# A change to a kernel

A Trainium2 kernel in Tile for eight cores. Each change is traced through the code before it is run; then its result is given, and at the end why.

## The inputs

From the reference program:

~~~python
kernel_name = 'mk_flamingo_gated_d1_seqx_r4_c2dca7'
~~~

The reference program's inputs, by name, type and shape, before any split over the cores:

~~~text
x: bfloat16 [32, 256, 256]
ctx_768: bfloat16 [32, 77, 192]
g_xattn: bfloat16 [1]
g_ffn: bfloat16 [1]
L0_xattn_Wq: bfloat16 [256, 512]
L0_xattn_Wk: bfloat16 [192, 512]
L0_xattn_Wv: bfloat16 [192, 512]
L0_xattn_Wout: bfloat16 [512, 256]
L0_xattn_bout: bfloat16 [256]
L0_ffn_Wg: bfloat16 [16, 256]
L0_ffn_W1: bfloat16 [16, 256, 256]
L0_ffn_W2: bfloat16 [16, 128, 256]
L0_ffn_Ws1: bfloat16 [256, 512]
L0_ffn_Ws2: bfloat16 [256, 256]
~~~

## The kernel

This version passes the check below.

~~~python
import concourse.bass as bass
from concourse import mybir
from concourse.libnrt import (
    PhysicalAddress,
    get_dma_mask_from_physical,
    logical_to_physical_core_id,
)
BF = mybir.dt.bfloat16
F32 = mybir.dt.float32
U32 = mybir.dt.uint32
ACT = mybir.ActivationFunctionType
ALU = mybir.AluOpType
AX = mybir.AxisListType
ET = mybir.EngineType
MESH = ("core_a", "core_b", "hbm")
def input_shard_spec():
    return {"x": (MESH, None, None), "ctx_768": (MESH, None, None)}
SEM = 0.17
def walk(t, chain, free, marks, keep=False):
    free = dict(free)
    ready = None
    for eng, cost in chain:
        if eng == "W":
            t = max(t, marks[cost])
        elif eng == "S":
            if keep:
                marks[cost] = t
        elif eng == "R":
            ready = t - SEM
        else:
            t = max(t, free[eng]) + cost
            free[eng] = t
            t += SEM
    return t, free, t if ready is None else ready
def run(tasks, t0, banks, slack):
    free = {e: t0 for e in "PAVGD"}
    done = {}
    marks = {}
    ring = [t0] * banks
    ready, step = {}, {}
    live = list(tasks)
    while live:
        cands = []
        for name, gen, deps in live:
            if any(d.lstrip("~") not in done for d in deps):
                continue
            if name not in step:
                step[name] = next(gen, None)
            if step[name] is None:
                continue
            nb, chain, _ = step[name]
            r = max([t0, ready.get(name, 0.0)] + [done[d] for d in deps if d[0] != "~"] + ring[:nb])
            cands.append((name, r, nb, chain))
        best = None
        for i, (name, r, nb, chain) in enumerate(cands):
            head = next(e for e, _ in chain if e not in "WSR")
            start = max([r, free[head]] + [marks[c] for e, c in chain[:1] if e == "W"])
            end, after, _ = walk(r, chain, free, marks)
            ok = True
            for _, hr, hn, hc in cands[:i]:
                if walk(hr, hc, after, marks)[0] > walk(hr, hc, free, marks)[0] + slack[name[0] in "hme"]:
                    ok = False
                    break
            if ok and (best is None or start < best[0] - 1e-6):
                best = (start, name, r, chain, nb)
        _, name, r, chain, nb = best
        end, free, ready[name] = walk(r, chain, free, marks, True)
        step[name][2]()
        ring = sorted(ring[nb:] + [end] * nb)
        gen = next(g for n, g, _ in live if n == name)
        step[name] = next(gen, None)
        if step[name] is None:
            done[name] = end
            live = [t for t in live if t[0] != name]
def kernel(tc, ins, outs):
    nc = tc.nc
    x, ctx = ins["x"], ins["ctx_768"]
    out = outs[0]
    B, S, D, M, C, E, H = 4, 256, 256, 77, 192, 16, 128
    NT = 8
    RG = [list(range(8))]
    with (
        tc.sbuf_pool(name="const", bufs=1) as cp,
        tc.sbuf_pool(name="act", bufs=1) as ap_,
        tc.sbuf_pool(name="work", bufs=2) as wp,
    ):
        xs = ap_.tile([128, NT, D], BF, name="xs")
        ctxs = ap_.tile([M, B, C], BF, name="ctxs")
        recv = ap_.tile([128, 8, NT, D], BF, name="recv")
        ob = ap_.tile([128, NT, D], BF, name="ob")
        wq = cp.tile([128, 2, 512], BF, name="wq")
        wk = cp.tile([128, 2, 512], BF, name="wk")
        wv = cp.tile([128, 2, 512], BF, name="wv")
        wo = cp.tile([128, 4, D], BF, name="wo")
        bo = cp.tile([128, D], BF, name="bo")
        gx = cp.tile([128, 1], BF, name="gx")
        gf = cp.tile([128, 1], BF, name="gf")
        wg = cp.tile([E, D], BF, name="wg")
        w1 = cp.tile([128, E, 2, 256], BF, name="w1")
        w2 = cp.tile([128, E, D], BF, name="w2")
        ws1 = cp.tile([128, 2, 512], BF, name="ws1")
        ws2 = cp.tile([128, 2, D], BF, name="ws2")
        xv = x.rearrange("b (t p) d -> p (b t) d", p=128)
        def load_x(b):
            nc.sync.dma_start(out=xs[:, 2 * b : 2 * b + 2, :], in_=xv[:, 2 * b : 2 * b + 2, :])
        def load_kv(eng, w, n):
            eng.dma_start(out=w[:, 0, :], in_=ins[n][0:128, :])
            eng.dma_start(out=w[0:64, 1, :], in_=ins[n][128:192, :])
        warm = cp.tile([128, 1], F32, name="warm")
        nc.vector.memset(warm[:], 0.0)
        zero = cp.tile([128, 512], BF, name="zero")
        nc.vector.memset(zero[:], 0.0)
        load_x(0)
        nc.scalar.dma_start(out=ctxs[:], in_=ctx.rearrange("b m c -> m b c"))
        nc.scalar.activation(warm[:], warm[:], ACT.Exp)
        load_kv(nc.sync, wk, "L0_xattn_Wk")
        nc.scalar.dma_start(out=wq[:], in_=ins["L0_xattn_Wq"].rearrange("(k p) n -> p k n", p=128))
        for b in range(1, B):
            load_x(b)
        load_kv(nc.sync, wv, "L0_xattn_Wv")
        nc.sync.dma_start(out=gx[:], in_=ins["g_xattn"][None, :].to_broadcast([128, 1]))
        nc.sync.dma_start(out=gf[:], in_=ins["g_ffn"][None, :].to_broadcast([128, 1]))
        nc.sync.dma_start(out=bo[:], in_=ins["L0_xattn_bout"][None, :].to_broadcast([128, D]))
        nc.sync.dma_start(out=wg[:], in_=ins["L0_ffn_Wg"][:, :])
        nc.sync.dma_start(out=wo[:], in_=ins["L0_xattn_Wout"].rearrange("(k p) n -> p k n", p=128))
        nc.sync.dma_start(out=ws1[:], in_=ins["L0_ffn_Ws1"].rearrange("(k p) n -> p k n", p=128))
        nc.sync.dma_start(out=ws2[:], in_=ins["L0_ffn_Ws2"].rearrange("(k p) n -> p k n", p=128))
        for q in range(4):
            es = slice(4 * q, 4 * q + 4)
            nc.sync.dma_start(out=w1[:, es], in_=ins["L0_ffn_W1"][es].rearrange("e (k p) n -> p e k n", p=128))
            nc.sync.dma_start(out=w2[:, es], in_=ins["L0_ffn_W2"][es].rearrange("e p n -> p e n"))
        xnT = ap_.tile([128, 2, NT * 128], BF, name="xnT")
        xn2T = ap_.tile([128, 2, NT * 128], BF, name="xn2T")
        ctxT = ap_.tile([128, 2, B * M], BF, name="ctxT")
        kT = ap_.tile([128, 4, B * M], BF, name="kT")
        vs = ap_.tile([M, B, 8, 65], BF, name="vs")
        cwb = ap_.tile([128, B, E, 256], BF, name="cwb")
        lg = ap_.tile([128, NT, E], F32, name="lg")
        mx = ap_.tile([128, NT, 8], F32, name="mx")
        mi = ap_.tile([128, NT, 8], U32, name="mi")
        negms = [ap_.tile([128, 2, 128], BF, name=f"negm{b}") for b in range(B)]
        qT = ap_.tile([128, 4, NT * 128], BF, name="qT")
        wgT = ap_.tile([128, 2, E], F32, name="wgT")
        cwT = ap_.tile([E, NT * 128], BF, name="cwT")
        ident = cp.tile([128, 128], BF, name="ident")
        identf = cp.tile([128, 128], F32, name="identf")
        sel = cp.tile([128, 4, M], BF, name="sel")
        bt = cp.tile([128, D], F32, name="bt")
        xb = ap_.tile([128, NT, D], F32, name="xb")
        mhalf = cp.tile([128, 2], F32, name="mhalf")
        iota = cp.tile([128, E], F32, name="iota")
        tgx = cp.tile([128, 1], F32, name="tgx")
        tgf = cp.tile([128, 1], F32, name="tgf")
        nc.vector.memset(ident[:], 1.0)
        nc.vector.memset(mhalf[:], -0.5)
        nc.gpsimd.affine_select(
            out=ident[:], in_=ident[:], pattern=[[-1, 128]], compare_op=ALU.is_equal,
            fill=0.0, base=0, channel_multiplier=1,
        )
        nc.vector.memset(sel[:], 1.0)
        for t in negms:
            nc.vector.memset(t[:], 0.0)
        nc.vector.memset(vs[:, :, :, 64:65], 1.0)
        def late_consts():
            for r in (slice(0, 64), slice(64, 128)):
                nc.gpsimd.affine_select(
                    out=sel[r], in_=sel[r], pattern=[[-1, 4], [0, M]], compare_op=ALU.is_equal,
                    fill=0.0, base=0, channel_multiplier=1,
                )
            nc.gpsimd.tensor_copy(identf[:], ident[:])
            nc.gpsimd.iota(iota[:], pattern=[[1, E]], base=0, channel_multiplier=0,
                           allow_small_or_imprecise_dtypes=True)
        dram = nc.dram_tensor("cw_scratch", [B, E, 256], BF)
        with (
            tc.collective(replica_groups=RG, shared_outs=[recv[:]], sems=B + 1) as cc,
            tc.psum_pool(name="ps", bufs=1) as pp,
        ):
            def bank(shape, dt, name):
                return pp.tile(shape, dt, tag="mm", bufs=6, name=name)
            def stats(src, t0, n, tag):
                st = wp.tile([128, n, 6], F32, tag="st" + tag, bufs=4)
                mv = wp.tile([128, n, 2], F32, tag="mv" + tag, bufs=4)
                rs = wp.tile([128, n], F32, tag="rs" + tag, bufs=4)
                for i in range(n):
                    nc.vector.bn_stats(st[:, i, :], src[:, t0 + i, :])
                for i in range(n):
                    nc.vector.bn_aggr(mv[:, i, :], st[:, i, :])
                nc.vector.tensor_scalar(rs[:], mv[:, :, 1], 1e-5, None, ALU.add)
                nc.gpsimd.tensor_tensor(rs[:], rs[:], mhalf[:, 0:n], ALU.pow)
                return mv, rs
            xns, pTs, oTs, onss, xfs, cws, zs, pend = {}, {}, {}, {}, {}, {}, {}, {}
            def norms(b):
                loc = {}
                def f0():
                    loc["mv"], loc["rs"] = stats(xs, 2 * b, 2, "a")
                yield 0, [("V", 0.9), ("G", 0.7)], f0
                def f1():
                    mv, rs = loc["mv"], loc["rs"]
                    xn = wp.tile([128, 2, D], BF, tag="xn", bufs=4)
                    for i in range(2):
                        nc.vector.tensor_scalar(xn[:, i, :], xs[:, 2 * b + i, :], mv[:, i, 0:1], rs[:, i : i + 1], ALU.subtract, ALU.mult)
                    xns[b] = xn
                yield 0, [("V", 0.52)], f1
            def gates():
                def f():
                    nc.scalar.activation(tgx[:], gx[:], ACT.Tanh)
                    nc.scalar.activation(tgf[:], gf[:], ACT.Tanh)
                    nc.gpsimd.tensor_scalar(bt[:], bo[:], tgx[:], None, ALU.mult)
                yield 0, [("A", 0.2), ("G", 1.0)], f
                for t in range(NT):
                    def f(t=t):
                        nc.gpsimd.tensor_tensor(xb[:, t, :], xs[:, t, :], bt[:], ALU.add)
                    yield 0, [("G", 0.65)], f
            def context():
                for b in range(B):
                    def f(b=b):
                        tp = bank([128, 2, 128], BF, "tpc")
                        nc.tensor.transpose(tp[:, 0, 0:M], ctxs[:, b, 0:128], ident[0:M, 0:M])
                        nc.tensor.transpose(tp[0:64, 1, 0:M], ctxs[:, b, 128:192], ident[0:M, 0:M])
                        nc.scalar.copy(ctxT[:, 0, b * M : (b + 1) * M], tp[:, 0, 0:M])
                        nc.scalar.copy(ctxT[0:64, 1, b * M : (b + 1) * M], tp[0:64, 1, 0:M])
                    yield 1, [("P", 0.3), ("R", 0), ("A", 0.25)], f
                for c in range(4):
                    def f(c=c):
                        ps = bank([128, 512], F32, "psk")
                        nc.tensor.matmul(ps[:, 0 : B * M], lhsT=wk[:, 0, c * 128 : (c + 1) * 128], rhs=ctxT[:, 0, :], start=True, stop=False)
                        nc.tensor.matmul(ps[:, 0 : B * M], lhsT=wk[0:64, 1, c * 128 : (c + 1) * 128], rhs=ctxT[0:64, 1, :], start=False, stop=True)
                        nc.scalar.activation(kT[:, c, :], ps[:, 0 : B * M], ACT.Copy, scale=0.125)
                    yield 1, [("P", 0.43), ("R", 0), ("A", 0.31)], f
            def values(b):
                def f():
                    ps = bank([128, 512], F32, "psv")
                    nc.tensor.matmul(ps[0:M, :], lhsT=ctxT[:, 0, b * M : (b + 1) * M], rhs=wv[:, 0, :], start=True, stop=False)
                    nc.tensor.matmul(ps[0:M, :], lhsT=ctxT[0:64, 1, b * M : (b + 1) * M], rhs=wv[0:64, 1, :], start=False, stop=True)
                    nc.scalar.copy(vs[:, b, :, 0:64], ps[0:M, :].rearrange("p (h d) -> p h d", d=64))
                yield 1, [("P", 0.65), ("A", 0.48)], f
            def gate_weights():
                def f():
                    tpg = bank([128, 2, 128], BF, "tpg")
                    for k in range(2):
                        nc.tensor.transpose(tpg[:, k, 0:E], wg[:, k * 128 : (k + 1) * 128], ident[0:E, 0:E])
                    nc.scalar.copy(wgT[:], tpg[:, :, 0:E])
                yield 1, [("P", 0.2), ("A", 0.1)], f
            def queries(b):
                tok = slice(b * 256, (b + 1) * 256)
                def f():
                    xn = xns[b]
                    tp = bank([128, 2, 256], BF, "tpx")
                    for i in range(2):
                        for k in range(2):
                            nc.tensor.transpose(tp[:, k, i * 128 : (i + 1) * 128], xn[:, i, k * 128 : (k + 1) * 128], ident[:])
                    nc.scalar.copy(xnT[:, :, tok], tp[:])
                yield 1, [("P", 0.3), ("A", 0.48)], f
                for c2 in range(2):
                    def f(c2=c2):
                        ps = bank([128, 2, 256], F32, "psq")
                        for j in range(2):
                            c = 2 * c2 + j
                            for k in range(2):
                                nc.tensor.matmul(ps[:, j, :], lhsT=wq[:, k, c * 128 : (c + 1) * 128], rhs=xnT[:, k, tok], start=(k == 0), stop=(k == 1))
                        (nc.scalar.copy, nc.vector.tensor_copy)[c2](qT[:, 2 * c2 : 2 * c2 + 2, tok], ps[:])
                    yield 1, [("P", 0.53)] + [("R", 0)] * (c2 == 0) + [("AV"[c2], 0.55), ("S", f"q{b}{c2}")], f
            def scores(b):
                tok = slice(b * 256, (b + 1) * 256)
                cm = slice(b * M, (b + 1) * M)
                negm = negms[b]
                for i in range(2):
                    def f(i=i):
                        tt = slice(b * 256 + i * 128, b * 256 + (i + 1) * 128)
                        pss = [bank([128, 512], F32, f"psd{hp}") for hp in range(2)]
                        for c in range(4):
                            for hp in range(2):
                                r = slice(64 * hp, 64 * hp + 64)
                                nc.tensor.matmul(pss[hp][:, c * M : (c + 1) * M], lhsT=qT[r, c, tt], rhs=kT[r, c, cm], start=True, stop=True)
                        for hp in range(2):
                            nc.vector.tensor_reduce(
                                negm[:, i, 64 * hp : 64 * hp + 4],
                                pss[hp][:, 0 : 4 * M].rearrange("p (c m) -> p c m", m=M),
                                axis=AX.X, op=ALU.max, negate=True,
                            )
                    yield 2, ([("W", f"q{b}0")] if i == 0 else []) + [("P", 0.22)] + [("R", 0)] * (i == 0) + [("V", 0.8)], f
                nm = {}
                def f():
                    tpm = bank([128, 2, 128], BF, "tpm")
                    for i in range(2):
                        nc.tensor.transpose(tpm[:, i, :], negm[:, i, :], ident[:])
                    nm[0] = wp.tile([128, 256], BF, tag="nmT", bufs=4, name="nmT")
                    nc.vector.tensor_copy(nm[0][:], tpm[:].rearrange("p a b -> p (a b)"))
                yield 1, [("P", 0.14), ("V", 0.2)], f
                for c2 in range(2):
                    def f(c2=c2):
                        if c2 == 0:
                            pTs[b] = wp.tile([M, 2, 4, 256], BF, tag="pT", bufs=4, name="pT")
                        pT, nmT = pTs[b], nm[0]
                        sts = [bank([128, 2, 256], F32, f"sT{hp}") for hp in range(2)]
                        for j in range(2):
                            c = 2 * c2 + j
                            for hp in range(2):
                                r = slice(64 * hp, 64 * hp + 64)
                                nc.tensor.matmul(sts[hp][0:M, j, :], lhsT=kT[r, c, cm], rhs=qT[r, c, tok], start=True, stop=False)
                            for hp in range(2):
                                r = slice(64 * hp, 64 * hp + 64)
                                nc.tensor.matmul(sts[hp][0:M, j, :], lhsT=sel[r, c, :], rhs=nmT[r, :], start=False, stop=True)
                        for hp in range(2):
                            nc.scalar.activation(pT[:, hp, 2 * c2 : 2 * c2 + 2, :], sts[hp][0:M], ACT.Exp)
                    yield 2, [("P", 0.55)] + [("R", 0)] * (c2 == 0) + [("A", 0.98)], f
            def attend(b):
                tok = slice(b * 256, (b + 1) * 256)
                for i in range(2):
                    def f(i=i):
                        if i == 0:
                            oTs[b] = wp.tile([128, 4, 256], BF, tag="oT", bufs=4, name="oT")
                            onss[b] = []
                        pT = pTs[b]
                        it = slice(i * 128, (i + 1) * 128)
                        on = wp.tile([128, 4, 2, 64], BF, tag="on", bufs=4, name="on")
                        pos = []
                        for hp in range(2):
                            po = bank([128, 4, 65], F32, f"po{hp}")
                            for c in range(4):
                                nc.tensor.matmul(po[:, c, :], lhsT=pT[:, hp, c, it], rhs=vs[:, b, 2 * c + hp, :], start=True, stop=True)
                            pos.append(po)
                        rcs = []
                        for hp in range(2):
                            rc = wp.tile([128, 4, 1], F32, tag="rc", bufs=4)
                            nc.vector.reciprocal(rc[:], pos[hp][:, :, 64:65])
                            rcs.append(rc)
                        for hp in range(2):
                            nc.vector.tensor_tensor(on[:, :, hp, :], pos[hp][:, :, 0:64], rcs[hp][:].to_broadcast([128, 4, 64]), ALU.mult)
                        onss[b].append(on)
                    yield 2, [("P", 0.27)] + [("R", 0)] * (i == 0) + [("V", 1.0)], f
                for i in range(2):
                    def f(i=i):
                        it = slice(i * 128, (i + 1) * 128)
                        tpo = bank([128, 4, 128], BF, "tpo")
                        for c in range(4):
                            nc.tensor.transpose(tpo[:, c, :], onss[b][i][:, c, :, :].rearrange("p a d -> p (a d)"), ident[:])
                        nc.scalar.copy(oTs[b][:, :, it], tpo[:])
                    yield 1, [("P", 0.27)] + [("R", 0)] * (i == 0) + [("A", 0.48)], f
                loc = {}
                def f():
                    ys = bank([128, 2, 256], F32, "psy")
                    for i in range(2):
                        it = slice(i * 128, (i + 1) * 128)
                        for c in range(4):
                            nc.tensor.matmul(ys[:, i, :], lhsT=oTs[b][:, c, it], rhs=wo[:, c, :], start=(c == 0), stop=(c == 3))
                    for i in range(2):
                        nc.vector.scalar_tensor_tensor(
                            xb[:, 2 * b + i, :], ys[:, i, :], tgx[:], xb[:, 2 * b + i, :], ALU.mult, ALU.add)
                    loc["mv"], loc["rs"] = stats(xb, 2 * b, 2, "b")
                yield 1, [("P", 1.1), ("V", 1.95), ("G", 0.7)], f
                def f():
                    mv, rs = loc["mv"], loc["rs"]
                    xn2 = wp.tile([128, 2, D], F32, tag="xn2", bufs=2)
                    for i in range(2):
                        nc.vector.tensor_scalar(xn2[:, i, :], xb[:, 2 * b + i, :], mv[:, i, 0:1], rs[:, i : i + 1], ALU.subtract, ALU.mult)
                    loc["xn2"] = xn2
                yield 0, [("V", 0.65)], f
                def f():
                    xn2 = loc["xn2"]
                    tp = bank([128, 2, 256], F32, "tpy")
                    for i in range(2):
                        for k in range(2):
                            nc.tensor.transpose(tp[:, k, i * 128 : (i + 1) * 128], xn2[:, i, k * 128 : (k + 1) * 128], identf[:])
                    xf = wp.tile([128, 2, 256], F32, tag="xf", bufs=2)
                    nc.scalar.copy(xf[:], tp[:])
                    nc.gpsimd.tensor_copy(xn2T[:, :, tok], xf[:])
                    xfs[b] = xf
                yield 1, [("P", 0.6), ("A", 0.48)], f
            def route(b):
                tok = slice(b * 256, (b + 1) * 256)
                t2 = slice(2 * b, 2 * b + 2)
                bc = [128, 2, E]
                loc = {}
                def f():
                    xf = xfs[b]
                    ps = bank([128, 2, E], F32, "psr")
                    for i in range(2):
                        for k in range(2):
                            nc.tensor.matmul(ps[:, i, :], lhsT=xf[:, k, i * 128 : (i + 1) * 128], rhs=wgT[:, k, :], start=(k == 0), stop=(k == 1))
                    nc.vector.tensor_copy(lg[:, t2, :], ps[:])
                    for i in range(2 * b, 2 * b + 2):
                        nc.vector.max(mx[:, i, :], lg[:, i, :])
                    ex = wp.tile(bc, F32, tag="ex")
                    nc.vector.tensor_tensor(ex[:], lg[:, t2, :], mx[:, t2, 0:1].to_broadcast(bc), ALU.subtract)
                    nc.scalar.activation(ex[:], ex[:], ACT.Tanh, scale=0.5)
                    for i in range(2 * b, 2 * b + 2):
                        nc.vector.max_index(mi[:, i, :], mx[:, i, :], lg[:, i, :])
                    mf = wp.tile([128, 2, 2], F32, tag="mf")
                    nc.vector.tensor_copy(mf[:], mi[:, t2, 0:2])
                    loc["ex"], loc["mf"] = ex, mf
                yield 1, [("P", 1.05), ("V", 1.1)], f
                def f():
                    ex, mf = loc["ex"], loc["mf"]
                    e1 = wp.tile(bc, F32, tag="e1")
                    sm = wp.tile([128, 2, 1], F32, tag="sm")
                    m0 = wp.tile(bc, F32, tag="m0")
                    m1 = wp.tile(bc, F32, tag="m1")
                    cw = wp.tile(bc, BF, tag="cw")
                    io = iota[:, None, :].to_broadcast(bc)
                    nc.vector.tensor_scalar(e1[:], ex[:], -1.0, 1.0, ALU.mult, ALU.add)
                    nc.vector.tensor_tensor(m0[:], io, mf[:, :, 0:1].to_broadcast(bc), ALU.is_equal)
                    nc.vector.reciprocal(e1[:], e1[:])
                    nc.vector.tensor_tensor(m1[:], io, mf[:, :, 1:2].to_broadcast(bc), ALU.is_equal)
                    nc.vector.scalar_tensor_tensor(ex[:], ex[:], 1.0, e1[:], ALU.add, ALU.mult)
                    nc.vector.tensor_tensor(m0[:], m0[:], m1[:], ALU.add)
                    nc.vector.tensor_reduce(sm[:], ex[:], axis=AX.X, op=ALU.add)
                    nc.vector.tensor_tensor(m0[:], m0[:], ex[:], ALU.mult)
                    nc.vector.reciprocal(sm[:], sm[:])
                    nc.vector.tensor_tensor(cw[:], m0[:], sm[:].to_broadcast(bc), ALU.mult)
                    cws[b] = cw
                yield 0, [("V", 1.5)], f
                def f():
                    tpw = bank([128, 2, 128], BF, "tpw")
                    for i in range(2):
                        nc.tensor.transpose(tpw[0:E, i, :], cws[b][:, i, :], ident[:])
                    nc.vector.tensor_copy(cwT[:, tok], tpw[0:E].rearrange("p a b -> p (a b)"))
                    nc.sync.dma_start(out=dram[b], in_=cwT[:, tok])
                    for es in (slice(0, 4), slice(4, 8), slice(8, 16)):
                        nc.sync.dma_start(
                            out=cwb[:, b, es, :], in_=dram[b, es][None].to_broadcast([128, es.stop - es.start, 256]))
                yield 1, [("P", 0.2), ("V", 0.2)], f
            def down(b, last):
                hh, wds, first = pend[b].pop(0)
                z = zs[b]
                for i in range(2):
                    for j in range(2):
                        nc.tensor.matmul(
                            z[:, i, :], lhsT=hh[:, j, i * 128 : (i + 1) * 128], rhs=wds[j],
                            start=(first and j == 0 and i == 0), stop=(last and j == 1), skip_group_check=True,
                        )
            def gate_up(b, u):
                tk = slice(b * 256, (b + 1) * 256)
                es = [E, E + 1] if u == 0 else [2 * u - 2, 2 * u - 1]
                loc = {}
                def gu(ps, off):
                    for j, e in enumerate(es):
                        for k in range(2):
                            if e < E:
                                w = w1[:, e, k, off * 128 : off * 128 + 128]
                            else:
                                w = ws1[:, k, off * 256 + j * 128 : off * 256 + j * 128 + 128]
                            nc.tensor.matmul(ps[:, j, :], lhsT=w, rhs=xn2T[:, k, tk], start=(k == 0), stop=(k == 1))
                def f():
                    pg = bank([128, 2, 256], F32, "g")
                    gu(pg, 1)
                    sg = wp.tile([128, 2, 256], BF, tag="sg", bufs=4)
                    nc.scalar.activation(sg[:], pg[:], ACT.Silu)
                    loc["sg"] = sg
                yield 1, [("P", 0.53), ("R", 0), ("A", 0.48), ("S", f"g{b}")], f
                def f():
                    pu = bank([128, 2, 256], F32, "u")
                    gu(pu, 0)
                    sg = loc["sg"]
                    hh = wp.tile([128, 2, 256], BF, tag="hh", bufs=4)
                    if u > 0:
                        sc = wp.tile([128, 2, 256], BF, tag="sc", bufs=4)
                        nc.gpsimd.tensor_tensor(sc[:], sg[:], cwb[:, b, es[0] : es[0] + 2, :], ALU.mult)
                        nc.vector.tensor_tensor(hh[:], pu[:], sc[:], ALU.mult)
                    else:
                        nc.vector.tensor_tensor(hh[:], pu[:], sg[:], ALU.mult)
                    loc["hh"] = hh
                if u > 0:
                    yield 1, [("P", 0.53), ("R", 0), ("W", f"g{b}"), ("W", f"c{b}"), ("G", 1.1), ("V", 0.62), ("S", f"h{b}{u}")], f
                else:
                    yield 1, [("P", 0.53), ("R", 0), ("W", f"g{b}"), ("V", 0.6), ("S", f"h{b}{u}")], f
                def f():
                    wds = [w2[:, e, :] if e < E else ws2[:, j, :] for j, e in enumerate(es)]
                    pend.setdefault(b, []).append((loc["hh"], wds, u == 0))
                    if u > 1:
                        down(b, False)
                if u > 1:
                    yield 0, [("W", f"h{b}{u-2}"), ("P", 0.53), ("R", 0)], f
                else:
                    f()
            def shared(b):
                zs[b] = pp.tile([128, 2, D], F32, tag="z", bufs=2, name="z")
                yield from gate_up(b, 0)
            def moe(b):
                for u in range(1, 9):
                    yield from gate_up(b, u)
            def ending(b):
                if b + 1 < B:
                    yield from shared(b + 1)
                yield 0, [("W", f"h{b}7"), ("P", 0.53), ("R", 0)], lambda: down(b, False)
                yield 0, [("W", f"h{b}8"), ("P", 0.53)], lambda: down(b, True)
                yield 0, [("V", 0.8)], lambda: finish(b)
            ov = out.rearrange("(r b) (t p) d -> r p (b t) d", r=8, p=128)
            def finish(b):
                pieces = [(2 * b, 2, b)] if b < B - 1 else [(2 * b, 1, b), (2 * b + 1, 1, b + 1)]
                z = zs[b]
                for t0, nt, sem in pieces:
                    for t in range(t0, t0 + nt):
                        nc.vector.scalar_tensor_tensor(
                            ob[:, t, :], z[:, t - 2 * b, :], tgf[:], xb[:, t, :], ALU.mult, ALU.add)
                    send(slice(t0, t0 + nt), sem)
            def send(ts, n):
                for arm in tc.SwitchCoreId([ET.Pool, ET.SP], n=128):
                    me = arm.logical % 8
                    base = arm.logical - me
                    if me == 0:
                        if n == 0:
                            cc.wait_entry_barrier(synchronizes=[recv[:]])
                        total = 0
                        for r in range(1, 8):
                            src = logical_to_physical_core_id(base + r, arm.node_id_4, trn_type="TRN2")
                            total += bin(get_dma_mask_from_physical(src, arm.pa.phys)).count("1")
                        cc.wait_inc(cc.sems[n], total, acquire=[recv[:, :, ts, :]])
                        nc.sync.dma_start(out=ov[0, :, ts, :], in_=ob[:, ts, :])
                        for t in range(ts.start, ts.stop):
                            nc.sync.dma_start(out=ov[1:8, :, t, :].rearrange("r p d -> p r d"), in_=recv[:, 1:8, t, :])
                    else:
                        dst = logical_to_physical_core_id(base, arm.node_id_4, trn_type="TRN2")
                        pa = PhysicalAddress.from_phys(dst, node_id=arm.node_id_4)
                        cc.remote_dma(
                            recv[:, me, ts, :].rearrange("p t d -> p (t d)"),
                            ob[:, ts, :].rearrange("p t d -> p (t d)"),
                            remote_sem=cc.sems[n],
                            pid=pa.pnc, routing_id=pa.rid,
                            dma_engine_mask=get_dma_mask_from_physical(arm.pa.phys, dst),
                        )
            wps = bank([128, 512], F32, "wps")
            for _ in range(8):
                nc.tensor.matmul(wps[:], lhsT=zero[:, 0:128], rhs=zero[:], start=True, stop=True)
            late_consts()
            tasks = [("n0", norms(0), []), ("q0", queries(0), ["n0"]), ("ctx", context(), []), ("s0", scores(0), ["q0", "ctx"])]
            tasks += [("v0", values(0), ["ctx"]), ("gates", gates(), ["ctx"]), ("gw", gate_weights(), ["v0"])]
            tasks += [("a0", attend(0), ["s0", "v0", "gates"]), ("r0", route(0), ["a0", "gw"])]
            for b in range(1, B):
                tasks += [(f"n{b}", norms(b), [f"n{b-1}"]), (f"q{b}", queries(b), [f"n{b}"]), (f"s{b}", scores(b), [f"q{b}", "ctx"])]
            tasks += [(f"v{b}", values(b), ["v0"]) for b in range(1, B)]
            for b in range(B):
                if b:
                    tasks += [(f"a{b}", attend(b), [f"s{b}", f"v{b}", "gates"]), (f"r{b}", route(b), [f"a{b}", "gw"])]
                tasks += [(f"c{b}", iter([(0, [("D", 4.8), ("S", f"c{b}")], lambda: None)]), [f"r{b}"])]
            tasks += [("h0", shared(0), ["s3", "a0"])]
            for b in range(B):
                tasks += [(f"m{b}", moe(b), [f"~c{b}", f"e{b-1}" if b else "h0"])]
                tasks += [(f"e{b}", ending(b), [f"m{b}"] + ([f"a{b+1}"] if b + 1 < B else []))]
            engines = {ET.PE, ET.Activation, ET.DVE, ET.Pool}
            with tc.manual_schedule(engines=engines):
                run(tasks, 11.0, 6, (0.6, 1.2))
~~~

## The check

Each version is built for the chip and then run in the instruction-level simulator with its race detector on. The run must end, and the outputs must be finite and agree with the reference within bounds. A version can fail by a data race, a semaphore race, a deadlock, NaN or inf, wrong values, a read of memory that it has not written, or a refusal by the build. The simulator fills memory that was never written with NaN and refuses most reads of bytes that still belong to an earlier tile. Tile gives a tile its slot at its first write; tiles of one tag take their slots in the order in which the code first writes them, while other ready work may be reordered; a deadlock over slots is found when the kernel is built.

## Change 1, to the kernel above

~~~diff
--- before.py
+++ after.py
@@ -285,8 +285,8 @@
                     for i in range(2):
                         nc.tensor.transpose(tpm[:, i, :], negm[:, i, :], ident[:])
                     nm[0] = wp.tile([128, 256], BF, tag="nmT", bufs=4, name="nmT")
-                    nc.vector.tensor_copy(nm[0][:], tpm[:].rearrange("p a b -> p (a b)"))
-                yield 1, [("P", 0.14), ("V", 0.2)], f
+                    nc.scalar.copy(nm[0][:], tpm[:].rearrange("p a b -> p (a b)"))
+                yield 1, [("P", 0.14), ("A", 0.28)], f
                 for c2 in range(2):
                     def f(c2=c2):
                         if c2 == 0:
@@ -348,14 +348,17 @@
                         nc.vector.scalar_tensor_tensor(
                             xb[:, 2 * b + i, :], ys[:, i, :], tgx[:], xb[:, 2 * b + i, :], ALU.mult, ALU.add)
                     loc["mv"], loc["rs"] = stats(xb, 2 * b, 2, "b")
-                yield 1, [("P", 1.1), ("V", 1.95), ("G", 0.7)], f
+                yield 1, [("P", 1.1), ("V", 1.95), ("G", 0.95)], f
                 def f():
                     mv, rs = loc["mv"], loc["rs"]
                     xn2 = wp.tile([128, 2, D], F32, tag="xn2", bufs=2)
-                    for i in range(2):
-                        nc.vector.tensor_scalar(xn2[:, i, :], xb[:, 2 * b + i, :], mv[:, i, 0:1], rs[:, i : i + 1], ALU.subtract, ALU.mult)
+                    nb = wp.tile([128, 2], F32, tag="nb", bufs=2)
+                    nc.gpsimd.tensor_tensor(nb[:], mv[:, :, 0], rs[:], ALU.mult)
+                    nc.gpsimd.tensor_scalar(nb[:], nb[:], -1.0, None, ALU.mult)
+                    for i in range(2):
+                        nc.scalar.activation(xn2[:, i, :], xb[:, 2 * b + i, :], ACT.Identity, bias=nb[:, i : i + 1], scale=rs[:, i : i + 1])
                     loc["xn2"] = xn2
-                yield 0, [("V", 0.65)], f
+                yield 0, [("A", 0.8)], f
                 def f():
                     xn2 = loc["xn2"]
                     tp = bank([128, 2, 256], F32, "tpy")
@@ -387,7 +390,7 @@
                     for i in range(2 * b, 2 * b + 2):
                         nc.vector.max_index(mi[:, i, :], mx[:, i, :], lg[:, i, :])
                     mf = wp.tile([128, 2, 2], F32, tag="mf")
-                    nc.vector.tensor_copy(mf[:], mi[:, t2, 0:2])
+                    nc.gpsimd.tensor_copy(mf[:], mi[:, t2, 0:2])
                     loc["ex"], loc["mf"] = ex, mf
                 yield 1, [("P", 1.05), ("V", 1.1)], f
                 def f():
@@ -399,17 +402,17 @@
                     cw = wp.tile(bc, BF, tag="cw")
                     io = iota[:, None, :].to_broadcast(bc)
                     nc.vector.tensor_scalar(e1[:], ex[:], -1.0, 1.0, ALU.mult, ALU.add)
-                    nc.vector.tensor_tensor(m0[:], io, mf[:, :, 0:1].to_broadcast(bc), ALU.is_equal)
+                    nc.gpsimd.tensor_tensor(m0[:], io, mf[:, :, 0:1].to_broadcast(bc), ALU.is_equal)
                     nc.vector.reciprocal(e1[:], e1[:])
-                    nc.vector.tensor_tensor(m1[:], io, mf[:, :, 1:2].to_broadcast(bc), ALU.is_equal)
+                    nc.gpsimd.tensor_tensor(m1[:], io, mf[:, :, 1:2].to_broadcast(bc), ALU.is_equal)
                     nc.vector.scalar_tensor_tensor(ex[:], ex[:], 1.0, e1[:], ALU.add, ALU.mult)
-                    nc.vector.tensor_tensor(m0[:], m0[:], m1[:], ALU.add)
+                    nc.gpsimd.tensor_tensor(m0[:], m0[:], m1[:], ALU.add)
                     nc.vector.tensor_reduce(sm[:], ex[:], axis=AX.X, op=ALU.add)
                     nc.vector.tensor_tensor(m0[:], m0[:], ex[:], ALU.mult)
                     nc.vector.reciprocal(sm[:], sm[:])
                     nc.vector.tensor_tensor(cw[:], m0[:], sm[:].to_broadcast(bc), ALU.mult)
                     cws[b] = cw
-                yield 0, [("V", 1.5)], f
+                yield 0, [("V", 1.25)], f
                 def f():
                     tpw = bank([128, 2, 128], BF, "tpw")
                     for i in range(2):
~~~

### Trace

1. Diff, hunk by hunk.
 - `scores`: the copy of `tpm` (PSUM, tag `mm`, BF) into `nm[0]` (tag `nmT`, 4 slots) moves from VectorE to ScalarE; the chain becomes `("A", 0.28)`.
 - `attend`, `psy` step: only the Pool estimate changes, 0.7 to 0.95.
 - `attend`, `xn2` step: new tile `nb` [128, 2] F32, tag `nb`, 2 slots. Two GpSimd instructions fill it, and two `activation(... ACT.Identity, bias, scale)` write `xn2`. The chain becomes `("A", 0.8)`.
 - `route`, first step: `mf` is copied from `mi` (U32) on GpSimd.
 - `route`, second step: `m0`, `m1` and their sum move to GpSimd; the estimate becomes 1.25.

2. The `nmT` copy. `tpm[:].rearrange("p a b -> p (a b)")` is 256 BF elements, contiguous, 512 B in one bank. The Trainium skill's PSUM page lets ScalarE read any dtype at a multiple of its element size. The narrow-write rule concerns PSUM outputs, and this output is in SBUF. All 128 columns of `negm[:, i, :]` are transposed; columns outside 0..3 and 64..67 come from `nc.vector.memset(t[:], 0.0)`. The reader, `rhs=nmT[r, :]`, takes the same tile through `nm[0]`, which is set before the `c2` steps. One `nmT` tile exists per `b`, four in all, for four slots, so none is reused.

3. Bank collisions there. The transposes write `tpm` and then ScalarE reads it; Tile orders RAW on the tile, and no second engine now reads it. The bank's next tenant waits for the release, which now depends on ScalarE. Nothing is unordered.

4. Is `nb` complete before it is read? `nc.gpsimd.tensor_tensor(nb[:], mv[:, :, 0], rs[:], ALU.mult)` writes both columns. Inputs: `mv` is [128, 2, 6→2] statistics written by `bn_aggr(mv[:, i, :], ...)` for i = 0, 1; `mv[:, :, 0]` has shape [128, 2] with step 2. `rs` [128, 2] is finished by GpSimd `ALU.pow`. Then `tensor_scalar(nb[:], nb[:], -1.0, None, ALU.mult)` runs in place over the same partitions. Consecutive Pool instructions do not order the Q7 cores against each other, but core k reads only the partitions it wrote itself, and Tile tracks the tile as well. (The shape written above for `mv` is simply [128, n, 2].) `mv` and `rs` come from `loc`, filled by the preceding step of the same generator.

5. Value of `xn2`. The old form is (x − mean)·rs. The new one is fma(x, rs, −mean·rs), which is algebraically equal. Trip i = 0 uses `nb[:, 0:1]` and `rs[:, 0:1]`; i = 1 uses columns 1. The ScalarE page gives `func(scale * in + bias)` with per-partition [128,1] operands for both. Rounding differs at fp32 level, scaled by |mean·rs|; for layer-normalised rows of ordinary data that is around 1e-7. A router choice could flip only on a near-tie of that size. Identity is listed with a budget of 1 ULP, and cheap functions appear in every table set, so neither wrong table data nor missing function follows.

6. Slots of `nb`, `xn2`, `mvb`, `rsb`. For b = 0 and b = 1, `nb` takes slots 0 and 1; b = 2 needs slot 0, whose readers are the two activations emitted in the very same closure as its writes. So every reader of the old `nb` precedes the new writer in emission order. `xn2` is live from this step to the `tpy` step. Could three `attend` bodies stand between the two? That would need `a2` to pass its `xn2` step while `a0` or `a1` waits to issue one P step; the list gives earlier tasks priority, and `ok` refuses a step delaying an earlier candidate beyond the slack. `a0` must also end before `h0`, `e0` waits for `a1`. The exact simulated times are not computable here, so a small chance remains; no concrete order with three is found.

7. Does a cost change break `run`? Heads are still "P" or "A", both keys of `free`. `best` exists whenever `cands` is nonempty, since the first candidate has no earlier one to delay. `marks` reads: `q{b}0` is stored by `queries` before `scores` may start; `g{b}`, `h{b}{u}` are stored by earlier steps of their chain; `c{b}` by task `c{b}`, required through `~c{b}`. None of those chains changed. The Pool work hidden from the `("A", 0.8)` chain alters only the estimate.

8. Engine-order cycle? Each closure is emitted whole, and engines in `manual_schedule` keep that order. ScalarE waits on GpSimd for `nb`; GpSimd may first have to finish an earlier `sc` product waiting for `cwb` DMAs. Those DMAs follow an earlier `cwT` copy on VectorE, also earlier in emission. Every edge points backwards, so no cycle arises from these new waits. Inside `send`, the Pool arm of core 0 waits on other cores' writes, and those cores do not wait on its later Pool work.

9. `mf` on GpSimd: `mi[:, t2, 0:2]` is U32 in SBUF, written by `max_index` for both tiles of the batch; output F32 [128, 2, 2]. No PSUM is involved, so the GpSimd ban is not met. Indices 0..15 are exact in fp32.

10. `m0`/`m1`: `iota` is F32 [128, 16], broadcast over dim 1; `mf[:, :, 0:1]` broadcast over the last dim; shape [128, 2, 16] on both sides. Both inputs and output are SBUF, F32. Comparison as an elementwise GpSimd op is not listed specifically by the Trainium skill; `ALU.pow`, add and mult already run there, and `affine_select` uses `is_equal`, which is suggestive rather than proof. Then `m0 += m1` on GpSimd, and VectorE's `tensor_tensor(m0[:], m0[:], ex[:], ALU.mult)` reads it after a Tile wait. `m0` and `m1` have 2 slots, and all uses sit in this closure; `mf` and `ex` span two closures, as earlier, with only one route rarely overlapping another. First-write engines changed for `mf`, `m0`, `m1`, but each tag still has one writing engine in order of `b`.

11. Shared port between VectorE and GpSimd: an exclusive lock costs time, not correctness.

12. Space, in bytes per partition with 32 B padding. `xs`, `ctxs`, `recv`, `ob`: 42496. Weights, gates, `bo`, `wg`, `warm`, `zero`: 37984, making 80480. The other `act`/`const` tiles from `xnT` to `tgf`: 73056, making 153536. Work: `xn` 4096, `pT` 16384, `oT` 8192, `on` 4096, `nmT` 2048, `xn2` 4096, `xf` 4096, `sg`/`hh`/`sc` 12288, totalling 55296, making 208832. Statistics 1024, `rc` 128, `ex`/`e1`/`m0`/`m1` 1024, `cw` 128, `mf` and `sm` 128: 211264. `nb` adds 2 × 32 = 64, giving 211328 against about 208 KiB. It fits by about 1,500.

13. Weighing. No certain fault is found. The residual risks are GpSimd's acceptance of `is_equal` and a reordered emission that overfills a two-slot tag. The riskiest new access is ScalarE's read of `nb` as bias, closed by the two GpSimd lines that write all of `nb[:]` before it under Tile's tracking. The forecast is a pass.

Verdict before the run: it passes the check (chance of passing: 86 in 100).

### Result

The version was refused by the build.

~~~text
AssertionError: tensor_tensor on nc.gpsimd: is_equal with in0 dt.float32, in1 dt.float32 and out dt.float32 has no Pool-engine datapath: with a floating-point out the Pool engine runs only pow, or add, subtract and mult on floating-point inputs (neuron-cc: NCC_IBIR766 "the Pool engine only supports pow/add/subtract/mult for float TensorTensor", or NCC_IXCG966 / NCC_IXCG083 when in0 is a 32- or 64-bit integer); use nc.vector.tensor_tensor
~~~

## Trying a fix

Step 10 of the trace took up the faulty lines and left GpSimd's acceptance of `is_equal` open; step 13 kept it as a risk. The message settles it: in0, in1 and out are dt.float32, as `iota`, `mf` and `m0`/`m1` are, and with a floating-point out the Pool engine runs only pow, add, subtract and mult. Both comparisons must return to VectorE; the add may stay.

~~~diff
--- before.py
+++ after.py
@@ -403,7 +403,7 @@
                     io = iota[:, None, :].to_broadcast(bc)
                     nc.vector.tensor_scalar(e1[:], ex[:], -1.0, 1.0, ALU.mult, ALU.add)
-                    nc.gpsimd.tensor_tensor(m0[:], io, mf[:, :, 0:1].to_broadcast(bc), ALU.is_equal)
+                    nc.vector.tensor_tensor(m0[:], io, mf[:, :, 0:1].to_broadcast(bc), ALU.is_equal)
                     nc.vector.reciprocal(e1[:], e1[:])
-                    nc.gpsimd.tensor_tensor(m1[:], io, mf[:, :, 1:2].to_broadcast(bc), ALU.is_equal)
+                    nc.vector.tensor_tensor(m1[:], io, mf[:, :, 1:2].to_broadcast(bc), ALU.is_equal)
                     nc.vector.scalar_tensor_tensor(ex[:], ex[:], 1.0, e1[:], ALU.add, ALU.mult)
                     nc.gpsimd.tensor_tensor(m0[:], m0[:], m1[:], ALU.add)
~~~

The two refused comparisons run on VectorE as in the passing kernel. The add of `m0` and `m1` on GpSimd is a float32 add, which the message allows, and the `nb` product is a float32 mult. No tile is added by the patch. What remains is a fault that the build had not reached: the U32 to F32 copy of `mi` on GpSimd, the pointer bias and scale of `ACT.Identity`, or a slot deadlock from the new emission order. None looks likely. Chance of passing: 84 in 100.

The patched version passed the check.

The run confirms that the build accepts the patched version and that it passes every part of the check; it was not run on a chip. The patch cures the fault for the check and adds no needless order. It gives up only the move of the two comparisons. The forecast's "two refused comparisons" overcounts: the message refuses one `tensor_tensor`. The estimate `("V", 1.25)` stayed, though 1.5 stood there when both comparisons ran on VectorE.

## Why change 1 failed

The build's message gives the deciding rule: the Pool engine runs elementwise `tensor_tensor` with a floating-point output only for a short list of operators, and equality is not among them. The build applies it per instruction, whatever the order or the tile slots. Before the change both comparisons were issued on `nc.vector`, where the rule does not reach. The `m0` line of batch 0 is the likely one refused, being emitted first.

On a chip. The build refuses this version, so no program exists and nothing reaches a chip.

The trace in hindsight. Step 10 went wrong. It stood on the right lines and left the comparison open, then took `ALU.pow`, add, mult and an `affine_select` with `is_equal` as "suggestive rather than proof". `affine_select` is a different instruction, and its compare operator shows nothing about `tensor_tensor`. The printed code did show a telling fact: every Pool `tensor_tensor` of the passing kernel uses `ALU.pow`, `ALU.add` or `ALU.mult`. Step 13 kept the point as a residual risk and named another access as the riskiest.

Step 8 is also false where it says that the Pool arm of core 0 "waits on other cores' writes": here `cc.wait_inc` on `cc.sems[n]` without `block_collective=True` executes nothing and makes later accesses to `recv` wait; what Pool waits for there is `cc.wait_entry_barrier`. In step 4, "[128, 2, 6→2]" misstates the shape of `mv`, which is [128, 2, 2], as its parenthesis says. Step 7 says that the heads are "P" or "A", but the changed `route` chain `[("V", 1.25)]` heads with "V"; that is also a key of `free`, so nothing follows from the slip. In step 10, "one writing engine" for each tag holds only for first writes, since VectorE still writes `m0` in the product with `ex`.

The byte total in step 12 recounts to 211328. The overfilled two-slot tag of step 6 did not appear: the patched version keeps `xn2` and `nb` as the change wrote them, and it passes.

To carry over. When an elementwise `tensor_tensor` moves from `nc.vector` to `nc.gpsimd`, check its ALU operator and dtypes against what Pool runs for that instruction: with a floating-point output, only pow, or add, subtract and mult on floating-point inputs. The same operator in `affine_select` is no evidence.
